# A change to a kernel

A Trainium2 kernel in raw Bass. Each change is traced through the code before it is run; then its result is given, and at the end why.

## The inputs

From the reference program:

~~~python
kernel_name = 'mk_cond_seq_d2_seqx_r4_060ba0'
~~~

The reference program's inputs, by name, type and shape:

~~~text
x: float32 [4, 512, 256]
cond_2048: float32 [4, 512]
mask_BxS_ff1: float32 [4, 512]
mask_BxS_ik0: int32 [4, 512]
L0_cond_norm_w: float32 [256]
L0_cond_norm_b: float32 [256]
L0_cond_q_w: float32 [256, 256]
L0_cond_q_b: float32 [256]
L0_cond_k_w: float32 [256, 256]
L0_cond_k_b: float32 [256]
L0_cond_v_w: float32 [256, 256]
L0_cond_v_b: float32 [256]
L0_cond_emb_w: float32 [512, 512]
L0_cond_emb_b: float32 [512]
L0_cond_sb_norm_w: float32 [256]
L0_cond_sb_norm_b: float32 [256]
L0_cond_out_w: float32 [256, 256]
L0_cond_out_b: float32 [256]
L1_cond_norm_scale: float32 [256]
L1_cond_norm_bias: float32 [256]
L1_cond_Wq: float32 [256, 256]
L1_cond_bq: float32 [256]
L1_cond_Wk: float32 [256, 256]
L1_cond_bk: float32 [256]
L1_cond_Wv: float32 [256, 256]
L1_cond_bv: float32 [256]
L1_cond_film_emb_W: float32 [512, 512]
L1_cond_film_emb_b: float32 [512]
L1_cond_film_norm_scale: float32 [256]
L1_cond_film_norm_bias: float32 [256]
L1_cond_film_out_W: float32 [256, 256]
L1_cond_film_out_b: float32 [256]
~~~

## The kernel

This version passes the check below. Parts that the changes do not touch are left out, as marked.

~~~python
import concourse.bass as bass
from concourse import mybir
from contextlib import ExitStack
F32 = mybir.dt.float32
F32R = mybir.dt.float32r
BF16 = mybir.dt.bfloat16
I32 = mybir.dt.int32
ALU = mybir.AluOpType
ACT = mybir.ActivationFunctionType
AX = mybir.AxisListType
P = 128
LN_EPS = 1e-5
MASK_PENALTY = 1e6
HIDDEN_KEY = -1e30
RSQRT_GUESS = 1597463007.0
NEWTON_STEPS = 3
ROW_MASK = 64
ROW_MAX = 96
ROWS_SCORE = 96
ROWS_SHIFTED = 98
PLACES = {
    0: [[], [("v", 0)], [], [("ye", 3), ("v", 1)]],
# ... lines 23 to 38 left out
NEXT = ("zt", "qk", "ln_next", "ls_next", "z_next")
OWN = ("v", "c", "ye", "yt")
PREPARE = ("w_late", "film_rows", "film_turn", "bias_rows", "bias_turn")
NO_PRODUCT = ("w_late", "ye", "hi_a", "hi_c", "k1e", "k1n", "ls_a", "ls_b", "ls_c", "ls_next", "ln_a", "ln_b", "ln_c", "ln_next", "z_a", "z_b", "z_c", "z_next", "softmax_q")
WITH_PRODUCT = [piece for k in range(16) for place in PLACES[k] for piece in place if piece[0] not in NO_PRODUCT]
W_BANKS = 3
BANK = {piece: i % W_BANKS for some in (True, False)
        for i, piece in enumerate(piece for piece in WITH_PRODUCT if (piece[0] in PREPARE) == some)}
def film_seq_kernel(nc, x, cond_2048, mask_BxS_ff1, mask_BxS_ik0,
# ... lines 48 to 51 left out
    B, T, D = x.shape
    E = cond_2048.shape[1]
    H, DH = 16, 16
    TT = T // P
    KC = D // P
    EC = E // P
    HG = 4
    G = H // HG
    PV_PLACE = 2
    M_BANKS = 5 - W_BANKS
    M_HEAD = 32
    LEAD = 6
    assert T == 512 and D == H * DH == 256 and B == 4 and 2 * D == E
    ctx = ExitStack()
    with ctx:
        def sb(name, shape, dt=F32, scope=ctx):
            return scope.enter_context(nc.sbuf_tensor(name, shape, dt))
        def sem(name):
            return ctx.enter_context(nc.semaphore(name))
        wh = sb("w_hi", [P, 8, KC, D], F32R)
        wl = sb("w_lo", [P, 8, KC, D], F32R)
        Q0, K0, V0, K1, Q1, V1, O0, O1 = range(8)
# ... lines 74 to 84 left out
        film_now = sb("film_now", [P, 2, 2, KC])
# ... lines 86 to 109 left out
        k1rec = sb("k1rec", [P, KC])
        three_halves = sb("three_halves", [P, TT])
        ln = {n: dict(stats=sb(f"stats_{n}", [P, TT, 6]), sum=sb(f"sum_{n}", [P, TT, 2]),
                      diff=sb(f"diff_{n}", [P, TT]), nmean=sb(f"nmean_{n}", [P, TT]), shift=sb(f"shift_{n}", [P, TT]),
                      var=sb(f"var_{n}", [P, TT]), nhalf=sb(f"nhalf_{n}", [P, TT]), y=sb(f"rstd_{n}", [P, TT]),
                      t=sb(f"newton_{n}", [P, TT])) for n in ("next", "last")}
        s_ps, m_ps, y_ps, w_ps = [
            [ctx.enter_context(nc.psum_tensor(f"{name}_ps{i}", [P, T], F32)) for i in range(count)]
            for name, count in (("s", 2), ("m", M_BANKS), ("y", 1), ("w", W_BANKS))]
        TAIL_BANKS = [(bank, None) for bank in w_ps] + [(bank, "m_red") for bank in m_ps] + [
            (bank, "exp") for bank in s_ps]
        M_COUNT = H * TT
        M_BANK = [i % M_BANKS for i in range(M_COUNT - 1)] + [1]
        M_AGO = [next(a for a in range(1, M_COUNT) if M_BANK[i - a] == M_BANK[i]) for i in range(M_COUNT)]
        VW = DH + 1
        v_heads = v_aug[:, :, 0:H * VW].rearrange("p t (h d) -> p t h d", d=VW)
        vec_in, bias_in, outb_in, emb_in = sem("vec_in"), sem("bias_in"), sem("outb_in"), sem("emb_in")
        wqk_in, wv_in, w_late_in, bias_late_in, norm_in = (
            sem("wqk_in"), sem("wv_in"), sem("w_late_in"), sem("bias_late_in"), sem("norm_in"))
# ... lines 129 to 132 left out
        PER = {}
        def batch_sem(name, per):
            s = sem(name)
            PER[name] = per
            return s
        def at(name, b, n):
            return PER[name] * b + n
        S = {name: batch_sem(name, per) for name, per in dict(
# ... lines 141 to 159 left out
        wraw = sb("wraw", [P, 3, KC, D], F32, early)
# ... lines 161 to 165 left out
        brow = sb("brow", [1, 3, D], F32, early)
# ... lines 167 to 187 left out
        film_u = (sb("film_u", [P, T]), yt_sb)
# ... lines 189 to 196 left out
        NW0, NB0, NW1, NB1, FW0, FB0, FW1, FB1 = range(0, 16, 2)
        EB = 16
        CD = 24
        MC = 40
        fcols = cols[:, FW0:FW0 + 8].rearrange("p (l w c) -> p l w c", l=2, w=2)
        def scale_col(w, c):
            n = NW0 if w in (Q0, K0, V0) else NW1
            return cols[:, n + c:n + c + 1]
        def raw(w, c):
            return wperm[:, w, c, :] if w in (Q0, K0) else wraw[:, w, c, :] if w == V0 else wraw_late[:, w - K1, c, :]
        def tiles(ap):
            return ap.rearrange("(t p) d -> p t d", p=P)
        def regroup(ap):
            return ap.rearrange("p (g h d) -> p g d h", g=G, h=HG)
        FILM_STEPS = 11
        block = ctx.enter_context(nc.Block())
        def batch_of(name, n, b, first, last):
            if name in PREPARE:
                return b if first else None
            if name in NEXT or (name == "c" and n == 0):
                return None if last else b + 1
            if name in OWN and not (name in ("ye", "yt") and n == G - 1):
                return b
            return None if first else b - 1
        def pieces(k, place, b, first, last):
            for name, n in PLACES[k][place]:
                bb = batch_of(name, n, b, first, last)
                if bb is not None:
                    yield name, n, bb
        LAST_ONLY = [(name, n) for k in range(H) for place in PLACES[k] for name, n in place
                     if name not in NEXT + OWN + PREPARE or (name in ("ye", "yt") and n == G - 1)]
        TAIL_TURN = {}
        for piece_of_tail in LAST_ONLY:
            if piece_of_tail[0] not in NO_PRODUCT:
                TAIL_TURN[piece_of_tail] = (len(TAIL_TURN) + 1) % len(TAIL_BANKS)
        def bank_of(name, n, in_tail):
            if name in NO_PRODUCT:
                return None
            return TAIL_BANKS[TAIL_TURN[name, n]][0] if in_tail else w_ps[BANK[name, n]]
        def batches(eng, step, prepared, tail):
            for k in range(H):
                step(0, k, True, False)
            prepared()
            with eng.Fori(1, B - 1) as b:
                for k in range(H):
                    step(b, k, False, False)
            for k in range(H):
                step(B - 1, k, False, True)
            tail(B - 1)
        @block.sync
        def _(sp):
            def words(ap):
                return ap.bitcast(F32)
            for i, v in enumerate((norm_w0, norm_b0, norm_w1, norm_b1)):
                sp.dma_start(nrows[KC * i:KC * i + KC, :], v.rearrange("(c p) -> c p", p=P)).then_inc(norm_in, 16)
            row = 0
            for v, n in ((film_w0, KC), (film_b0, KC), (film_w1, KC), (film_b1, KC), (emb_b0, EC), (emb_b1, EC)):
                sp.dma_start(vrows[row:row + n, :], v.rearrange("(c p) -> c p", p=P)).then_inc(vec_in, 16)
                row += n
            sp.dma_start(vrows[CD - 8:CD - 8 + B * EC, :], cond_2048.rearrange("b (k p) -> (b k) p", p=P)).then_inc(vec_in, 16)
            sp.dma_start(vrows[MC - 8:MC - 8 + B * TT, :], mask_BxS_ff1.rearrange("b (t p) -> (b t) p", p=P)).then_inc(vec_in, 16)
            sp.dma_start(hrows_i[:, :], mask_BxS_ik0.rearrange("b (t p) -> (b t) p", p=P)).then_inc(vec_in, 16)
            sp.dma_start(wraw[:, V0, :, :], v_w0.rearrange("(c p) n -> p c n", p=P)).then_inc(wv_in, 16)
            for i, w in enumerate((k_w1, q_w1, v_w1, out_w0, out_w1)):
                sp.dma_start(wraw_late[:, i, :, :], w.rearrange("(c p) n -> p c n", p=P)).then_inc(w_late_in, 16)
            for i, w in enumerate((emb_w0, emb_w1)):
                sp.dma_start(embw[:, i, :, :], w.rearrange("(c p) n -> p c n", p=P)).then_inc(emb_in, 16)
            for i, v in enumerate((out_b0, out_b1)):
                sp.dma_start(outb[:, i, :], v.rearrange("(a n) -> a n", a=1).broadcast_to([P, D])).then_inc(outb_in, 16)
            def fill_group(b, g):
                mc, part = g // 2, slice(64 * (g % 2), 64 * (g % 2) + 64)
                for stack, i, order in ((qs[g], 0, (qk_hi, qk_hi, qk_lo, qk_lo)),
                                        (ks[g], 1, (qk_hi, qk_lo, qk_hi, qk_lo))):
                    for r, src in enumerate(order):
                        sp.dma_start(words(stack[DH * r:DH * r + DH, :, :]), words(src[part, i, mc, :]))\
                          .then_inc(fill[g], 16)
                for r, src in enumerate((mrow_hi, mrow_lo)):
                    sp.dma_start(words(ks[g][ROW_MASK + r:ROW_MASK + r + 1, :, :]),
                                 words(src[:, :]).unsqueeze(1).broadcast_to([1, HG, T])).then_inc(fill[g], 16)
            def shift_rows(b, g):
                sp.wait_ge(S["c_lo"], at("c_lo", b, g + 1))
                for r, src in enumerate((crow_hi, crow_lo)):
                    dst = qs[g][ROW_MAX + r:ROW_MAX + r + 1, :, :]
                    sp.dma_start(words(dst).rearrange("a h (t p) -> a (h t) p", p=P), words(src[:, :]))\
                      .then_inc(c_in[g % 2], 16)
            def step(b, k, first, last):
                if k in (0, 7, 9, 13) and not (last and k > 0):
                    h = k + LEAD
                    sp.wait_ge(S["m_red"], at("m_red", b, TT * h + 1))
                    if first and k == 0:
                        sp.wait_ge(stack_set, 12)
                    fill_group(*{0: (b, 3), 7: (b + 1, 0), 9: (b + 1, 1), 13: (b + 1, 2)}[k])
                if k in (2, 6, 10):
                    shift_rows(b, (k + 2) // 4)
                if not last and k == 14:
                    shift_rows(b + 1, 0)
            sp.wait_ge(S["mrow_lo"], 1)
            for g in range(3):
                sp.wait_ge(stack_set, 3 * g + 3)
                sp.wait_ge(S["qk_lo"], 2 * (g // 2) + 2)
                fill_group(0, g)
            shift_rows(0, 0)
            def tail(b):
                sp.wait_ge(S["stored"], at("stored", b + 1, 16))
            batches(sp, step, lambda: None, tail)
        def newton_fused(dve, which, name, b):
            t = ln[which]
            s, done = S[name], 0
            def after(ins, count=1):
                nonlocal done
                done += count
                ins.then_inc(s, count)
                dve.wait_ge(s, at(name, b, done))
            for _ in range(NEWTON_STEPS):
                after(dve.tensor_tensor(t["t"][:, :], t["y"][:, :], t["y"][:, :], ALU.mult))
                after(dve.tensor_tensor(t["t"][:, :], t["t"][:, :], t["nhalf"][:, :], ALU.mult))
                after(dve.scalar_tensor_tensor(t["y"][:, :], t["t"][:, :], 1.5, t["y"][:, :],
                                               ALU.add, ALU.mult), 2)
            dve.tensor_tensor(t["shift"][:, :], t["nmean"][:, :], t["y"][:, :], ALU.mult).then_inc(s, 1)
        def newton(pool, which, name, b):
            t = ln[which]
            s, done = S[name], 0
            def after(ins):
                nonlocal done
                done += 1
                ins.then_inc(s, 1)
                pool.wait_ge(s, at(name, b, done))
            for _ in range(NEWTON_STEPS):
# ... lines 325 to 327 left out
                after(pool.tensor_tensor(t["y"][:, :], t["y"][:, :], t["t"][:, :], ALU.mult))
            pool.tensor_tensor(t["shift"][:, :], t["nmean"][:, :], t["y"][:, :], ALU.mult).then_inc(s, 1)
        NEWTON = 4 * NEWTON_STEPS + 1
        STATS = TT + 8
        LN_OF = {"next": ("next", x_in, x_in), "a": ("last", y0, zn), "b": ("last", x_res, zn),
                 "c": ("last", yk, zn)}
        @block.gpsimd
        def _(pool):
# ... lines 336 to 339 left out
            for i, v in enumerate((q_b0, k_b0, v_b0)):
                pool.dma_start(brow[:, i, :], v.rearrange("(a n) -> a n", a=1)).then_inc(bias_in, 16)
            def piece(name, n, b, in_tail=False):
                if name.startswith("ls_"):
                    which = name[3:]
                    pool.wait_ge(S[f"bn_{which}"], at(f"bn_{which}", b, STATS))
                    if not in_tail:
                        newton(pool, LN_OF[which][0], f"newton_{which}", b)
                if name == "z_a":
                    pool.wait_ge(S["res_in"], at("res_in", b, 16))
                    if isinstance(b, int) and b == 0:
                        pool.wait_ge(outb_in, 32)
                    pool.tensor_tensor(x_res[:, :, :], x_res[:, :, :],
                                       outb[:, 0:1, :].broadcast_to([P, TT, D]), ALU.add)\
                        .then_inc(S["res_b"], 1)
                if name == "z_b":
                    pool.wait_ge(S["z_b"], at("z_b", b, 4))
                    pool.tensor_tensor(x_res[:, :, :], x_res[:, :, :],
                                       outb[:, 1:2, :].broadcast_to([P, TT, D]), ALU.add)\
                        .then_inc(S["res_c"], 1)
                if name in ("hi_a", "hi_c") and not in_tail:
                    f = "f" + name[-1]
                    pool.wait_ge(S[f + "_hi"], at(f + "_hi", b, n + 1))
                    pool.tensor_tensor(at_lo[:, n, :], film_h[:, n, :], at_hi[:, n, :].bitcast(F32),
                                       ALU.subtract).then_inc(S[f + "_lo"], 1)
            def step(b, k, first, last):
                for place in range(4):
                    for name, n, bb in pieces(k, place, b, first, last):
                        piece(name, n, bb)
            def tail(b):
                for name, n in LAST_ONLY:
                    piece(name, n, b, True)
            def stack_rows(g):
                for i, (rows, value) in enumerate(((qs[g][ROW_MASK:ROW_MAX, :, :], 1.0),
                                                   (ks[g][ROW_MASK:ROW_MAX, :, :], 0.0),
                                                   (ks[g][ROW_MAX:ROWS_SHIFTED, :, :], 1.0))):
                    pool.memset(rows.bitcast(F32), value).then_inc(stack_set, 1)
                    pool.wait_ge(stack_set, 3 * g + i + 1)
# ... lines 378 to 400 left out
        def _(act):
            act.dma_start(x_in[:, :, :], tiles(x[0])).then_inc(S["x_in"], 16)
            for i, w in enumerate((q_w0, k_w0)):
                act.dma_start(wraw[:, i, :, :], w.rearrange("(c p) n -> p c n", p=P)).then_inc(wqk_in, 16)
            act.dma_start(mrow[:, :], mask_BxS_ff1[0:1, :]).then_inc(S["mrow_in"], 16)
            def weight_hi(w):
                for c in range(KC):
                    if w in (O0, O1):
                        act.activation(wh[:, w, c, :], raw(w, c), ACT.Copy).then_inc(w_hi_set, 1)
                    else:
                        act.activation(wh[:, w, c, :], raw(w, c), ACT.Copy, scale=scale_col(w, c)).then_inc(w_hi_set, 1)
            def piece(name, n, b, in_tail=False):
                w_now = bank_of(name, n, in_tail)
                if name == "zt":
                    if n == 0 and not (isinstance(b, int) and b == 0):
                        act.wait_ge(S["v_mm"], at("v_mm", b - 1, 2))
                    act.wait_ge(S["zt_mm"], at("zt_mm", b, n + 1))
                    act.activation(zt_hi[:, n, :], w_now[:, :], ACT.Copy).then_inc(S["zt_hi"], 1)
                elif name == "qk":
                    mc, i = n // 2, n % 2
                    if i == 0 and not (isinstance(b, int) and b == 0):
                        act.wait_ge(fill[2 * mc], 160 * b)
# ... lines 423 to 433 left out
                        act.activation(v_heads[:, t, :, 0:DH],
                                       w_now[:, D * (t % 2):D * (t % 2) + D].rearrange("p (h d) -> p h d", h=H),
                                       ACT.Copy, scale=mcol_now[:, t:t + 1]).then_inc(S["v_set"], 1)
                elif name in ("film_a", "film_c"):
                    f, layer = "f" + name[-1], 0 if name == "film_a" else 1
                    act.wait_ge(S[f + "_mm"], at(f + "_mm", b, n + 1))
                    if n == 0 and layer == 0:
                        act.wait_ge(S["film_now"], at("film_now", b, 2))
                    for which, func, dst in (("_u", ACT.Identity, film_u[n][:, :]), ("_t", ACT.Tanh, film_h[:, n, :])):
                        act.activation(dst, w_now[:, :], func, scale=film_now[:, layer, 0, n:n + 1],
                                       bias=film_now[:, layer, 1, n:n + 1]).then_inc(S[f + which], 1)
                elif name in ("hi_a", "hi_c"):
                    f = "f" + name[-1]
                    act.wait_ge(S[f + "_h"], at(f + "_h", b, n + 1))
                    act.activation(at_hi[:, n, :], film_h[:, n, :], ACT.Copy).then_inc(S[f + "_hi"], 1)
                elif name == "z1t":
                    act.wait_ge(S["z1_mm"], at("z1_mm", b, n + 1))
                    act.activation(at_hi[:, n, :], w_now[:, :], ACT.Copy).then_inc(S["z1_hi"], 1)
                elif name == "w_late":
# ... lines 453 to 467 left out
                elif name in ("z_a", "z_b", "z_c", "z_next"):
                    which = name[2:]
                    scratch, src, dst = LN_OF[which]
                    t = ln[scratch]
                    act.wait_ge(S[f"newton_{which}"], at(f"newton_{which}", b, NEWTON))
                    for i in range(TT):
                        act.activation(dst[:, i, :], src[:, i, :], ACT.Identity, scale=t["y"][:, i:i + 1],
                                       bias=t["shift"][:, i:i + 1]).then_inc(S[f"z_{which}"], 1)
                elif name == "k1n":
                    for c in range(KC):
# ... lines 478 to 492 left out
            def load_batch(b):
                if not isinstance(b, int) or b > 0:
                    act.wait_ge(S["zt_mm"], at("zt_mm", b - 1, 2))
                act.dma_start(x_in[:, :, :], tiles(x[b])).then_inc(S["x_in"], 16)
            def load_mask(b):
                if not isinstance(b, int) or b > 0:
                    act.wait_ge(fill[G - 1], 160 * b)
                act.dma_start(mrow[:, :], mask_BxS_ff1[bass.ds(b, 1), :]).then_inc(S["mrow_in"], 16)
            def load_last(b):
                act.wait_ge(S["stored"], at("stored", b, 16))
                act.dma_start(x_res[:, :, :], tiles(x[b])).then_inc(S["res_in"], 16)
                act.dma_start(hide[:, :].bitcast(I32), mask_BxS_ik0[bass.ds(b, 1), :].broadcast_to([P, T])).then_inc(S["hide_in"], 16)
            def store(b):
                act.wait_ge(S["oc_set"], at("oc_set", b, 2))
                act.dma_start(tiles(out[b]), x_res[:, :, :]).then_inc(S["stored"], 16)
            def exponentials(b, k, j):
                act.wait_ge(S["s_mm"], at("s_mm", b, HG * k + j + 1))
                if not (isinstance(b, int) and H * b + k < 2):
                    act.wait_ge(S["pv"], at("pv", b, HG * (k - 2) + j + 1))
                act.activation(probs[:, k % 2, j, :], s_ps[j % 2][:, :], ACT.Exp).then_inc(S["exp"], 1)
            def step(b, k, first, last):
                if k == 0:
                    if not last:
                        load_batch(b + 1)
                if k == 1 and not first:
                    load_last(b - 1)
                if k == 2 and not last:
                    load_mask(b + 1)
                for place in range(4):
                    exponentials(b, k, place)
                    for name, n, bb in pieces(k, place, b, first, last):
                        piece(name, n, bb)
                if k == H - 1 and not first:
                    store(b - 1)
            def tail(b):
                for name, n in LAST_ONLY:
                    piece(name, n, b, True)
                    if name == "ye":
                        load_last(b)
                store(b)
# ... lines 533 to 546 left out
            def prepared():
                act.wait_ge(w_lo_set, 16)
                act.wait_ge(film_set, FILM_STEPS)
                act.wait_ge(bias_set, 10)
                act.sem_inc(S["stored"], 16)
            batches(act, step, prepared, tail)
        @block.vector
        def _(dve):
            nm = nc.vector
            def statistics(which, b, part, wait=None):
                scratch, src, _ = LN_OF[which]
                t = ln[scratch]
                s, name, done = S[f"bn_{which}"], f"bn_{which}", 0 if part == 0 else TT
                def then(ins):
                    nonlocal done
                    done += 1
                    ins.then_inc(s, 1)
                def settled():
                    dve.wait_ge(s, at(name, b, done))
# ... lines 566 to 586 left out
            dve.memset(ones_row[:, :].bitcast(F32), 1.0).then_inc(ones_set, 1)
            statistics("next", 0, 0, lambda i: dve.wait_ge(S["x_in"], 16))
            statistics("next", 0, 1)
            dve.wait_ge(cols_mm, 1)
# ... lines 591 to 597 left out
            for i in range(2):
                dve.tensor_copy(bperm[:, i, :].rearrange("p (g d h) -> p g d h", g=G, d=DH),
                                regroup(brow[:, i, :])).then_inc(perm_set, 1)
            def weight_lo(w):
                dve.wait_ge(w_hi_set, 2 * w + 2)
                for c in range(KC):
                    if w in (O0, O1):
                        dve.tensor_tensor(wl[:, w, c, :], raw(w, c), wh[:, w, c, :].bitcast(F32), ALU.subtract)\
                           .then_inc(w_lo_set, 1)
                    else:
                        dve.scalar_tensor_tensor(wl[:, w, c, :], raw(w, c), scale_col(w, c),
                                                 wh[:, w, c, :].bitcast(F32), ALU.mult, ALU.subtract)\
                           .then_inc(w_lo_set, 1)
            def split_bias(dst, rows, ps, done):
                dve.tensor_tensor(rows, ps, rows, ALU.add).then_inc(bias_set, 1)
                dve.wait_ge(bias_set, done + 1)
                dve.tensor_copy(bias_hi[:, dst], rows).then_inc(bias_set, 1)
                dve.wait_ge(bias_set, done + 2)
                dve.tensor_tensor(bias_lo[:, dst], rows, bias_hi[:, dst].bitcast(F32), ALU.subtract)\
                   .then_inc(bias_set, 1)
            weight_lo(Q0)
            weight_lo(K0)
            def piece(name, n, b, in_tail=False):
                w_now = bank_of(name, n, in_tail)
                if name.startswith("ln_"):
                    which = name[3:]
                    ready = {"next": lambda i: dve.wait_ge(S["x_in"], at("x_in", b, 16)),
                             "a": lambda i: dve.wait_ge(S["y_set"], at("y_set", b, G)),
                             "b": lambda i: dve.wait_ge(S["oa_set"], at("oa_set", b, i // 2 + 1)),
                             "c": lambda i: dve.wait_ge(S["y1_set"], at("y1_set", b, i + 1))}[which]
                    statistics(which, b, 0, ready)
                elif name.startswith("ls_"):
                    which = name[3:]
                    statistics(which, b, 1)
                    if in_tail:
                        dve.wait_ge(S[f"bn_{which}"], at(f"bn_{which}", b, STATS))
                        newton_fused(dve, LN_OF[which][0], f"newton_{which}", b)
                elif name in ("z_a", "z_b"):
                    if name == "z_a":
                        dve.tensor_copy(film_now[:, :, 0, :].unsqueeze(3), film_s[:, :, :, bass.ds(b, 1)]).then_inc(S["film_now"], 1)
                        dve.tensor_copy(film_now[:, :, 1, :].unsqueeze(3), film_t[:, :, :, bass.ds(b, 1)]).then_inc(S["film_now"], 1)
                        dve.tensor_copy(own_now[:, :], own_key[:, bass.ds(b * TT, TT)]).then_inc(S["own"], 1)
                    else:
# ... lines 641 to 663 left out
                elif name == "yt":
                    dve.wait_ge(S["yt_mm"], at("yt_mm", b, n + 1))
                    heads = w_now[:, :].rearrange("p (t h d) -> p t h d", h=HG, d=M_HEAD)
                    dve.reciprocal(recip[:, :].rearrange("p (t h) -> p t h", h=HG), heads[:, :, :, DH])\
                       .then_inc(S["y_rec"], 1)
                    dve.wait_ge(S["y_rec"], at("y_rec", b, n + 1))
                    dst = y0[:, :, HG * DH * n:HG * DH * (n + 1)].rearrange("p t (h d) -> p t h d", h=HG)
                    dve.tensor_tensor(dst, heads[:, :, :, 0:DH],
                                      recip[:, :].rearrange("p (t h) -> p t h", h=HG).unsqueeze(3)
                                      .broadcast_to([P, TT, HG, DH]), ALU.mult).then_inc(S["y_set"], 1)
                elif name in ("film_a", "film_c"):
                    f = "f" + name[-1]
                    dve.wait_ge(S[f + "_t"], at(f + "_t", b, n + 1))
                    dve.scalar_tensor_tensor(film_h[:, n, :], film_h[:, n, :], 1.0, film_u[n][:, :],
                                             ALU.add, ALU.mult).then_inc(S[f + "_h"], 1)
                elif name in ("hi_a", "hi_c") and in_tail:
                    f = "f" + name[-1]
                    dve.wait_ge(S[f + "_hi"], at(f + "_hi", b, n + 1))
                    dve.tensor_tensor(at_lo[:, n, :], film_h[:, n, :], at_hi[:, n, :].bitcast(F32),
                                      ALU.subtract).then_inc(S[f + "_lo"], 1)
                elif name == "out_a":
                    dve.wait_ge(S["oa_mm"], at("oa_mm", b, n + 1))
                    dve.wait_ge(S["res_b"], at("res_b", b, 1))
                    xr = x_res[:, 2 * n:2 * n + 2, :].rearrange("p t d -> p (t d)")
                    dve.tensor_tensor(xr, w_now[:, :], xr, ALU.add).then_inc(S["oa_set"], 1)
                elif name == "z1t":
                    dve.wait_ge(S["z1_hi"], at("z1_hi", b, n + 1))
                    dve.tensor_tensor(at_lo[:, n, :], w_now[:, :], at_hi[:, n, :].bitcast(F32), ALU.subtract)\
                       .then_inc(S["z1_lo"], 1)
                elif name == "k1":
                    dve.wait_ge(S["k1_mm"], at("k1_mm", b, n + 1))
                    dve.wait_ge(S["hide_set"], at("hide_set", b, 1))
                    dve.scalar_tensor_tensor(k1[:, n, :], w_now[:, :], bias_cols[:, 4 + n:5 + n], hide[:, :],
                                             ALU.add, ALU.add).then_inc(S["k1_b"], 1)
                    dve.wait_ge(S["k1_b"], at("k1_b", b, n + 1))
                    dve.tensor_reduce(k1max[:, n:n + 1], k1[:, n, :], AX.X, ALU.max, negate=True)\
# ... lines 700 to 713 left out
                elif name == "film_turn":
                    dve.wait_ge(film_mm, 3)
                    dve.tensor_tensor(emb_e[:, :, :, :, :].rearrange("p l w c b -> p (l w c) b"),
                                      w_now[:, 0:32].rearrange("p (f b) -> p f b", b=B),
                                      cols[:, EB:EB + 2 * EC].unsqueeze(2).broadcast_to([P, 2 * EC, B]),
                                      ALU.add).then_inc(film_set, 1)
                    dve.wait_ge(film_set, 3)
                    for l in range(2):
# ... lines 722 to 731 left out
                        dve.scalar_tensor_tensor(film_t[:, l, :, :], emb_e[:, l, 1, :, :], 0.5, emb_q[:, l, :, :],
                                                 ALU.mult, ALU.add).then_inc(film_set, 1)
                elif name == "bias_rows":
                    dve.wait_ge(bias_late_in, 16 * 3)
# ... lines 736 to 748 left out
                elif name == "softmax_q":
                    dve.wait_ge(S["q1_exp"], at("q1_exp", b, 1))
                    dve.tensor_reduce(q1sum[:, :], q1[:, :, :].rearrange("p t (h d) -> p (t h) d", h=H),
                                      AX.X, ALU.add).then_inc(S["q1_sum"], 1)
                    dve.wait_ge(S["q1_sum"], at("q1_sum", b, 1))
                    dve.reciprocal(q1rec[:, :], q1sum[:, :]).then_inc(S["q1_rec"], 1)
# ... lines 755 to 759 left out
                elif name == "y1":
                    dve.wait_ge(S["y1_mm"], at("y1_mm", b, n + 1))
                    dve.wait_ge(S["q1_rec"], at("q1_rec", b, 1))
                    for t in (2 * n, 2 * n + 1):
                        dve.tensor_tensor(yk[:, t, :].rearrange("p (h d) -> p h d", h=H),
                                          w_now[:, D * (t % 2):D * (t % 2) + D].rearrange("p (h d) -> p h d", h=H),
                                          q1rec[:, H * t:H * t + H].unsqueeze(2).broadcast_to([P, H, DH]),
                                          ALU.mult).then_inc(S["y1_set"], 1)
                elif name == "out_c":
                    dve.wait_ge(S["oc_mm"], at("oc_mm", b, n + 1))
                    dve.wait_ge(S["res_c"], at("res_c", b, 1))
                    xr = x_res[:, 2 * n:2 * n + 2, :].rearrange("p t d -> p (t d)")
                    dve.tensor_tensor(xr, w_now[:, :], xr, ALU.add).then_inc(S["oc_set"], 1)
            def mask_row(b):
                dve.wait_ge(S["mrow_in"], at("mrow_in", b, 16))
                dve.tensor_scalar(mrow[:, :], mrow[:, :], -1.0, MASK_PENALTY, ALU.add, ALU.mult)\
                   .then_inc(S["mrow_shift"], 1)
                dve.wait_ge(S["mrow_shift"], at("mrow_shift", b, 1))
                dve.tensor_copy(mrow_hi[:, :], mrow[:, :]).then_inc(S["mrow_hi"], 1)
                dve.wait_ge(S["mrow_hi"], at("mrow_hi", b, 1))
                dve.tensor_tensor(mrow_lo[:, :], mrow[:, :], mrow_hi[:, :].bitcast(F32), ALU.subtract)\
                   .then_inc(S["mrow_lo"], 1)
            def mask_cols(b):
                dve.wait_ge(cols_set, 3)
                if not (isinstance(b, int) and b == 0):
                    dve.wait_ge(S["v_set"], at("v_set", b - 1, 4))
                dve.tensor_copy(mcol_now[:, :], cols[:, bass.ds(b * TT + MC, TT)]).then_inc(S["mcol"], 1)
            def maximum(b, h, t):
                g, j = h // HG, h % HG
                if j == 0 and t == 0 and not (isinstance(b, int) and G * b + g < 2):
                    dve.wait_ge(S["c_mm"], at("c_mm", b, g - 1))
                dve.wait_ge(S["m_mm"], at("m_mm", b, TT * h + t + 1))
                dve.tensor_reduce(negmax[:, g % 2, TT * j + t:TT * j + t + 1], m_ps[M_BANK[TT * h + t]][:, :], AX.X,
                                  ALU.max, negate=True).then_inc(S["m_red"], 1)
            def step(b, k, first, last):
                for place in range(TT):
                    if not (last and k + LEAD >= H):
                        maximum(b + (k + LEAD) // H, (k + LEAD) % H, place)
                    before = (k, place - 1) if place > 0 else (k - 1, TT - 1)
                    if before[0] >= 0:
                        for name, n, bb in pieces(*before, b, first, last):
                            piece(name, n, bb)
            def full_step(b, k, first, last):
                if k == 0:
                    mask_cols(b)
                step(b, k, first, last)
                if k == 3 and not last:
                    mask_row(b + 1)
            def tail(b):
                for name, n in LAST_ONLY:
                    piece(name, n, b, True)
            dve.wait_ge(bias_mm, 1)
            dve.wait_ge(perm_set, 4)
            bp = bperm[:, :, :].rearrange("a w d -> a (w d)")
            dve.tensor_tensor(bp, m_ps[0][0:1, :], bp, ALU.add).then_inc(bias_set, 1)
            piece("zt", 0, 0)
            piece("zt", 1, 0)
            dve.wait_ge(bias_mm, 2)
            dve.tensor_copy(bias_cols[:, 0:4], m_ps[1][:, 0:4]).then_inc(bias_set, 1)
            mask_row(0)
            for n in range(4):
                piece("qk", n, 0)
            dve.wait_ge(vec_in, 16 * 9)
            dve.tensor_scalar(hrows[:, :], hrows_i[:, :], 1.0, None, ALU.is_equal).then_inc(hid_rows, 1)
            dve.wait_ge(bias_mm, 3)
            split_bias(slice(0, D), brow[:, 2, :], s_ps[0][0:1, 0:D], 2)
            weight_lo(V0)
            dve.wait_ge(cols_mm, 3)
            dve.tensor_copy(cols[:, 8:56], y_ps[0][:, 8:56]).then_inc(cols_set, 1)
            dve.tensor_scalar(own_key[:, :], y_ps[0][:, 56:56 + B * TT], -1.0, 1.0, ALU.mult, ALU.add)\
               .then_inc(cols_set, 1)
            dve.wait_ge(cond_set, 1)
            dve.tensor_scalar(cond_h[:, :], cols[:, CD:CD + B * EC], 0.5, None, ALU.mult).then_inc(cond_set, 1)
            dve.wait_ge(cond_set, 2)
            dve.scalar_tensor_tensor(cond_s[:, :], cond_t[:, :], 1.0, cond_h[:, :], ALU.add, ALU.mult)\
# ... lines 835 to 837 left out
                    maximum(0, h, t)
                if h == HG:
                    piece("c", 0, 0)
            def prepared():
                dve.wait_ge(bias_mm, 6)
                dve.wait_ge(film_mm, 3)
            batches(dve, full_step, prepared, tail)
        @block.tensor
        def _(pe):
            free = [None] * len(TAIL_BANKS)
            def split_product(dst, lhs, rhs, extra=None, stop_all=True):
                terms = [(a, c, b2) for c in range(KC) for a, b2 in ((0, 0), (0, 1), (1, 0))]
                for i, (a, c, b2) in enumerate(terms):
                    ins = pe.matmul(dst, lhs[a](c), rhs[b2](c), start=(i == 0),
                                    stop=(i == len(terms) - 1 and extra is None))
                if extra is not None:
                    for i, row in enumerate((bias_hi, bias_lo)):
                        ins = pe.matmul(dst, ones_row[:, :], row[:, extra], start=False, stop=(i == 1))
                return ins
            def shift_product(dst, nb, w_of):
                for c in range(KC):
                    ins = pe.matmul(dst, cols[:, nb + c:nb + c + 1], w_of(c), start=(c == 0), stop=(c == KC - 1))
                ins.then_inc(bias_mm, 1)
            def weights(w, cols_of=slice(0, D)):
                return [lambda c: wh[:, w, c, cols_of], lambda c: wl[:, w, c, cols_of]]
            def tokens(hi, lo, t=None):
                s = slice(0, T) if t is None else slice(P * t, P * t + P)
                return [lambda c: hi[:, c, s], lambda c: lo[:, c, s]]
            def turn(dst, src, c, blocks_of, arrived=None):
                for t in range(TT):
                    if arrived is not None:
                        pe.wait_ge(*arrived(t))
                    ins = pe.transpose(dst[:, P * t:P * t + P], blocks_of(src, t, c), ident[:, :])
                return ins
            token_block = lambda src, t, c: src[:, t, P * c:P * c + P]
            feature_block = lambda src, t, c: src[:, c, P * t:P * t + P]
            def piece(name, n, b, in_tail=False):
                if name in NO_PRODUCT:
                    return
                bank = TAIL_TURN[name, n] if in_tail else BANK[name, n]
                w_now = bank_of(name, n, in_tail)
                if free[bank] is not None:
                    pe.wait_ge(*free[bank])
                def give(reader, b, n):
                    free[bank] = (S[reader], at(reader, b, n))
                if name == "zt":
                    turn(w_now, x_in, n, token_block, (lambda t: (S["z_next"], at("z_next", b, t + 1))) if n == 0 else None).then_inc(S["zt_mm"], 1)
                    give("zt_lo", b, n + 1)
                elif name == "qk":
                    mc, i = n // 2, n % 2
# ... lines 888 to 902 left out
                elif name == "c":
                    pe.wait_ge(S["m_red"], at("m_red", b, 16 * n + 16))
                    pe.transpose(w_now[0:HG * TT, 0:P], negmax[:, n % 2, :], ident[:, :]).then_inc(S["c_mm"], 1)
                    give("c_lo", b, n + 1)
                elif name in ("film_a", "film_c"):
                    f = "f" + name[-1]
                    z = "z_" + name[-1]
                    turn(w_now, zn, n, token_block, (lambda t: (S[z], at(z, b, t + 1))) if n == 0 else None)\
                        .then_inc(S[f + "_mm"], 1)
                    give(f + "_t", b, n + 1)
                elif name in ("out_a", "out_c"):
# ... lines 914 to 917 left out
                    for t in (2 * n, 2 * n + 1):
                        ins = split_product(w_now[:, D * (t % 2):D * (t % 2) + D], tokens(at_hi, at_lo, t),
                                            weights(w))
                    ins.then_inc(S[o + "_mm"], 1)
                    give(o + "_set", b, n + 1)
                elif name == "z1t":
# ... lines 924 to 933 left out
                elif name == "qv":
                    both = [lambda c: wh[:, Q1:V1 + 1, c, :], lambda c: wl[:, Q1:V1 + 1, c, :]]
                    split_product(w_now[:, :], tokens(at_hi, at_lo, n),
                                  both, extra=slice(D, 3 * D)).then_inc(S["qv_mm"], 1)
                    give("q1_sub", b, n + 1)
                elif name == "k1t":
# ... lines 940 to 998 left out
            def maxima_scores(b, h, t):
                g, j = h // HG, h % HG
                if t == 0 and j == 0:
                    pe.wait_ge(fill[h // HG], 160 * (b + 1))
                i = TT * h + t
                if not (isinstance(b, int) and M_COUNT * b + i < M_AGO[i]):
                    pe.wait_ge(S["m_red"], at("m_red", b, i - M_AGO[i] + 1))
                pe.matmul(m_ps[M_BANK[TT * h + t]][:, :], qs[g][0:ROWS_SCORE, j, P * t:P * t + P],
                          ks[g][0:ROWS_SCORE, j, :], start=True, stop=True).then_inc(S["m_mm"], 1)
            def scores(b, k, j):
                g, c = k // TT, k % TT
                if c == 0 and j == 0:
                    pe.wait_ge(c_in[g % 2], 32 * (2 * b + g // 2 + 1))
                if not (isinstance(b, int) and 64 * b + HG * k + j < 2):
                    pe.wait_ge(S["exp"], at("exp", b, HG * k + j - 1))
                pe.matmul(s_ps[j % 2][:, :], ks[g][0:ROWS_SHIFTED, j, P * c:P * c + P],
                          qs[g][0:ROWS_SHIFTED, j, :], start=True, stop=True).then_inc(S["s_mm"], 1)
            def products(b, k):
                g, c = k // TT, k % TT
                if c == 0 and not (isinstance(b, int) and G * b + g < 1):
                    pe.wait_ge(S["y_ev"], at("y_ev", b, g))
                if g == 0:
                    pe.wait_ge(S["v_set"], at("v_set", b, c + 1))
                for j in range(HG):
                    pe.wait_ge(S["exp"], at("exp", b, HG * k + j + 1))
                    v = VW * (HG * g + j)
                    pe.matmul(y_ps[0][M_HEAD * j:M_HEAD * j + M_HEAD, :], v_aug[:, c, v:v + M_HEAD],
                              probs[:, k % 2, j, :], start=(c == 0), stop=(c == TT - 1)).then_inc(S["pv"], 1)
            def step(b, k, first, last):
                for place in range(TT):
                    if not (last and k + LEAD >= H):
                        maxima_scores(b + (k + LEAD) // H, (k + LEAD) % H, place)
                    scores(b, k, place)
                    for name, n, bb in pieces(k, place, b, first, last):
                        piece(name, n, bb)
                    if place == PV_PLACE and (k > 0 or not first):
                        products(*((b, k - 1) if k > 0 else (b - 1, H - 1)))
            def full_step(b, k, first, last):
                if k == 0:
                    for i in range(W_BANKS):
                        free[i] = (S["m_red"], at("m_red", b, TT * LEAD + 1))
                step(b, k, first, last)
            def tail(b):
                products(b, H - 1)
                for i, (_, reader) in enumerate(TAIL_BANKS):
                    if reader is not None:
                        free[i] = (S[reader], at(reader, b, H * TT))
                for name, n in LAST_ONLY:
                    piece(name, n, b, True)
            pe.wait_ge(ident_set, 2)
            pe.wait_ge(norm_in, 16 * 4)
            pe.transpose(y_ps[0][:, 0:8], nrows[:, :], ident[0:8, 0:8]).then_inc(cols_mm, 1)
            pe.wait_ge(cols_set, 1)
            pe.wait_ge(perm_set, 2)
# ... lines 1053 to 1056 left out
            for i in range(2):
                for c in range(KC):
                    ins = pe.transpose(m_ps[1][:, 2 * i + c:2 * i + c + 1], bperm[0:1, i, P * c:P * c + P],
                                       ident[0:1, 0:1])
            ins.then_inc(bias_mm, 1)
            pe.wait_ge(w_lo_set, 4)
            for n in range(4):
                piece("qk", n, 0)
            pe.wait_ge(wv_in, 16)
            shift_product(s_ps[0][0:1, 0:D], NB0, lambda c: wraw[:, V0, c, :])
            pe.wait_ge(vec_in, 16 * 9)
            pe.transpose(y_ps[0][:, 8:56], vrows[:, :], ident[0:48, 0:48]).then_inc(cols_mm, 1)
            pe.wait_ge(hid_rows, 1)
            pe.transpose(y_ps[0][:, 56:56 + B * TT], hrows[:, :], ident[0:B * TT, 0:B * TT]).then_inc(cols_mm, 1)
            pe.wait_ge(bias_set, 5)
            pe.wait_ge(cols_set, 3)
            for h in range(LEAD):
                for t in range(TT):
                    maxima_scores(0, h, t)
                if h == HG:
                    piece("c", 0, 0)
            def prepared():
                pe.wait_ge(w_lo_set, 16)
                pe.wait_ge(film_set, FILM_STEPS)
                pe.wait_ge(bias_set, 10)
            batches(pe, full_step, prepared, tail)
_NAMES = ['x', 'cond_2048', 'mask_BxS_ff1', 'mask_BxS_ik0'] + [
# ... lines 1084 to 1087 left out
def kernel(**inputs):
# ... lines 1089 to 1094 left out
    for name in _NAMES:
        a = _np.ascontiguousarray(inputs[name])
        arrays[f"in_{name}"] = a
        args.append(nc.dram_tensor(f"in_{name}", a.shape, _mybir.dt.from_np(a.dtype), kind="ExternalInput").ap())
    result = nc.dram_tensor("out_0", inputs['x'].shape, _mybir.dt.float32, kind="ExternalOutput").ap()
# ... lines 1100 to 1103 left out
~~~

## The check

Each version is built for the chip and then run in the instruction-level simulator with its race detector on. The run must end, and the outputs must be finite and agree with the reference within bounds. A version can fail by a data race, a semaphore race, a deadlock, NaN or inf, wrong values, a read of memory that it has not written, or a refusal by the build. The simulator fills memory that was never written with NaN and refuses most reads of bytes that still belong to an earlier tile.

## Change 1, to the kernel above

~~~diff
--- before.py
+++ after.py
@@ -116,7 +116,7 @@
         s_ps, m_ps, y_ps, w_ps = [
             [ctx.enter_context(nc.psum_tensor(f"{name}_ps{i}", [P, T], F32)) for i in range(count)]
             for name, count in (("s", 2), ("m", M_BANKS), ("y", 1), ("w", W_BANKS))]
-        TAIL_BANKS = [(bank, None) for bank in w_ps] + [(bank, "m_red") for bank in m_ps] + [
+        BANKS = [(bank, None) for bank in w_ps] + [(bank, "m_red") for bank in m_ps] + [
             (bank, "exp") for bank in s_ps]
         M_COUNT = H * TT
         M_BANK = [i % M_BANKS for i in range(M_COUNT - 1)] + [1]
@@ -228,11 +228,17 @@
         TAIL_TURN = {}
         for piece_of_tail in LAST_ONLY:
             if piece_of_tail[0] not in NO_PRODUCT:
-                TAIL_TURN[piece_of_tail] = (len(TAIL_TURN) + 1) % len(TAIL_BANKS)
-        def bank_of(name, n, in_tail):
-            if name in NO_PRODUCT:
-                return None
-            return TAIL_BANKS[TAIL_TURN[name, n]][0] if in_tail else w_ps[BANK[name, n]]
+                TAIL_TURN[piece_of_tail] = (len(TAIL_TURN) + 1) % len(BANKS)
+        START_TURN = {("zt", 0): 0, ("zt", 1): 1, ("qk", 0): 2, ("qk", 1): W_BANKS + M_BANKS,
+                      ("qk", 2): 0, ("qk", 3): 1}
+        def turn_of(name, n, b, in_tail):
+            if in_tail:
+                return TAIL_TURN[name, n]
+            if name in ("zt", "qk") and isinstance(b, int) and b == 0:
+                return START_TURN[name, n]
+            return BANK[name, n]
+        def bank_of(name, n, b, in_tail):
+            return None if name in NO_PRODUCT else BANKS[turn_of(name, n, b, in_tail)][0]
         def batches(eng, step, prepared, tail):
             for k in range(H):
                 step(0, k, True, False)
@@ -410,7 +416,7 @@
                     else:
                         act.activation(wh[:, w, c, :], raw(w, c), ACT.Copy, scale=scale_col(w, c)).then_inc(w_hi_set, 1)
             def piece(name, n, b, in_tail=False):
-                w_now = bank_of(name, n, in_tail)
+                w_now = bank_of(name, n, b, in_tail)
                 if name == "zt":
                     if n == 0 and not (isinstance(b, int) and b == 0):
                         act.wait_ge(S["v_mm"], at("v_mm", b - 1, 2))
@@ -440,6 +446,8 @@
                     if n == 0 and layer == 0:
                         act.wait_ge(S["film_now"], at("film_now", b, 2))
                     for which, func, dst in (("_u", ACT.Identity, film_u[n][:, :]), ("_t", ACT.Tanh, film_h[:, n, :])):
+                        if in_tail and which == "_u":
+                            continue
                         act.activation(dst, w_now[:, :], func, scale=film_now[:, layer, 0, n:n + 1],
                                        bias=film_now[:, layer, 1, n:n + 1]).then_inc(S[f + which], 1)
                 elif name in ("hi_a", "hi_c"):
@@ -618,7 +626,7 @@
             weight_lo(Q0)
             weight_lo(K0)
             def piece(name, n, b, in_tail=False):
-                w_now = bank_of(name, n, in_tail)
+                w_now = bank_of(name, n, b, in_tail)
                 if name.startswith("ln_"):
                     which = name[3:]
                     ready = {"next": lambda i: dve.wait_ge(S["x_in"], at("x_in", b, 16)),
@@ -672,7 +680,14 @@
                                       recip[:, :].rearrange("p (t h) -> p t h", h=HG).unsqueeze(3)
                                       .broadcast_to([P, TT, HG, DH]), ALU.mult).then_inc(S["y_set"], 1)
                 elif name in ("film_a", "film_c"):
-                    f = "f" + name[-1]
+                    f, layer = "f" + name[-1], 0 if name == "film_a" else 1
+                    if in_tail:
+                        dve.wait_ge(S[f + "_mm"], at(f + "_mm", b, n + 1))
+                        dve.wait_ge(S["film_now"], at("film_now", b, 2))
+                        dve.tensor_scalar(film_u[n][:, :], w_now[:, :], film_now[:, layer, 0, n:n + 1],
+                                          film_now[:, layer, 1, n:n + 1], ALU.mult, ALU.add)\
+                           .then_inc(S[f + "_u"], 1)
+                        dve.wait_ge(S[f + "_u"], at(f + "_u", b, n + 1))
                     dve.wait_ge(S[f + "_t"], at(f + "_t", b, n + 1))
                     dve.scalar_tensor_tensor(film_h[:, n, :], film_h[:, n, :], 1.0, film_u[n][:, :],
                                              ALU.add, ALU.mult).then_inc(S[f + "_h"], 1)
@@ -822,7 +837,7 @@
             dve.wait_ge(vec_in, 16 * 9)
             dve.tensor_scalar(hrows[:, :], hrows_i[:, :], 1.0, None, ALU.is_equal).then_inc(hid_rows, 1)
             dve.wait_ge(bias_mm, 3)
-            split_bias(slice(0, D), brow[:, 2, :], s_ps[0][0:1, 0:D], 2)
+            split_bias(slice(0, D), brow[:, 2, :], m_ps[0][0:1, 0:D], 2)
             weight_lo(V0)
             dve.wait_ge(cols_mm, 3)
             dve.tensor_copy(cols[:, 8:56], y_ps[0][:, 8:56]).then_inc(cols_set, 1)
@@ -844,7 +859,7 @@
             batches(dve, full_step, prepared, tail)
         @block.tensor
         def _(pe):
-            free = [None] * len(TAIL_BANKS)
+            free = [None] * len(BANKS)
             def split_product(dst, lhs, rhs, extra=None, stop_all=True):
                 terms = [(a, c, b2) for c in range(KC) for a, b2 in ((0, 0), (0, 1), (1, 0))]
                 for i, (a, c, b2) in enumerate(terms):
@@ -874,8 +889,8 @@
             def piece(name, n, b, in_tail=False):
                 if name in NO_PRODUCT:
                     return
-                bank = TAIL_TURN[name, n] if in_tail else BANK[name, n]
-                w_now = bank_of(name, n, in_tail)
+                bank = turn_of(name, n, b, in_tail)
+                w_now = bank_of(name, n, b, in_tail)
                 if free[bank] is not None:
                     pe.wait_ge(*free[bank])
                 def give(reader, b, n):
@@ -1040,7 +1055,7 @@
                 step(b, k, first, last)
             def tail(b):
                 products(b, H - 1)
-                for i, (_, reader) in enumerate(TAIL_BANKS):
+                for i, (_, reader) in enumerate(BANKS):
                     if reader is not None:
                         free[i] = (S[reader], at(reader, b, H * TT))
                 for name, n in LAST_ONLY:
@@ -1063,7 +1078,7 @@
             for n in range(4):
                 piece("qk", n, 0)
             pe.wait_ge(wv_in, 16)
-            shift_product(s_ps[0][0:1, 0:D], NB0, lambda c: wraw[:, V0, c, :])
+            shift_product(m_ps[0][0:1, 0:D], NB0, lambda c: wraw[:, V0, c, :])
             pe.wait_ge(vec_in, 16 * 9)
             pe.transpose(y_ps[0][:, 8:56], vrows[:, :], ident[0:48, 0:48]).then_inc(cols_mm, 1)
             pe.wait_ge(hid_rows, 1)
~~~

### Trace

1. The hunks in order.
- `TAIL_BANKS` is renamed `BANKS`: indices 0-2 are `w_ps`, 3-4 `m_ps`, 5-6 `s_ps`.
- `START_TURN` and `turn_of` give batch 0's prologue pieces their own banks: zt0→0, zt1→1, qk0→2, qk1→`W_BANKS + M_BANKS` = 5 (`s_ps[0]`), qk2→0, qk3→1.
- ACT `piece`: new `bank_of` signature.
- ACT film: in the tail the `_u` activation is skipped, with its increment of `fa_u`/`fc_u`.
- DVE `piece`: new signature.
- DVE film: in the tail a `tensor_scalar` reads `w_now` (PSUM), writes `film_u[n]`, increments `f_u`.
- DVE `split_bias` reads `m_ps[0][0:1, 0:D]` instead of `s_ps[0]`.
- PE: `free` size and `bank = turn_of(...)`, tail loop renamed.
- PE: the V0 `shift_product` writes `m_ps[0][0:1, 0:D]` instead of `s_ps[0]`.

2. Do the three engines agree on banks? All call `turn_of` with the same `b`. "zt" and "qk" are in `NEXT`, so inside steps `batch_of` returns `b + 1`, never the integer 0; `START_TURN` applies in the prologue only. `TAIL_TURN` is unchanged, since `len(BANKS)` = 3+2+2 = 7 as before.

3. Prologue reuse of `w_ps`. zt0 takes bank 0 and `give("zt_lo", b, 1)`; qk2 then waits on `free[0]`. qk3 waits on `free[1]` = zt_lo 2. qk0 takes bank 2 with `free[2]` None. The `give` of "qk" (lines 888-902) and the PE prologue lines 1053-1056 are left out, so other prologue users of bank 2 are not visible. At step k=0, `free[i]` becomes `m_red` ≥ 25 for i in 0..2; that DVE reduction follows DVE's prologue `qk` pieces, and PE's maxima wait on `fill`, which follows `qk_lo`. Closed for the printed lines.

4. qk1 in `s_ps[0]`. Next writer is `scores(0, 0, 0)`: 64·0+0+0 < 2, so no `exp` wait, but `pe.wait_ge(c_in[0], 32)`. That DMA follows `sp.wait_ge(S["qk_lo"], 2 * (g // 2) + 2)`, which reaches 4 for g=2, then `shift_rows(0, 0)`. The count of 4 covers qk1's low part. In the tail `free[5]` is overwritten with `exp` ≥ at(b, 64). This reuse is ordered.

5. `m_ps[0]` as the new V0 target. The earlier reader is `dve.tensor_tensor(bp, m_ps[0][0:1, :], bp, ALU.add).then_inc(bias_set, 1)`. PE's transposes into `m_ps[1]` read `bperm`, that instruction's output; their wait sits in lines 1053-1056, left out. A printed chain also exists: PE's qk2 waits `free[0]` = zt_lo 1, incremented by DVE's `piece("zt", 0, 0)`, issued after the `bp` add. The next writer is `maxima_scores(0, 0, 0)` into `m_ps[M_BANK[0]]` = `m_ps[0]`, preceded by `pe.wait_ge(bias_set, 5)`. `split_bias(..., 2)` increments `bias_set` to 3 on the PSUM read, then 4 and 5. That wait closes the overwrite. `bias_mm` still reaches 3 at the same matmul, which has `start=(c == 0)`.

6. Legality of the new `tensor_scalar`. One tensor input from PSUM, two fp32 `[P, 1]` pointer scalars in SBUF of one dtype, SBUF output. `film_u[1]` is `yt_sb`, whose dtype is in left-out lines. `film_now` is written by DVE's own two copies in `z_a`, and `dve.wait_ge(S["film_now"], at("film_now", b, 2))` covers that read-after-write. Legal.

7. Counts of `f_u`. For batches 0..2 ACT increments twice per batch inside steps; batch 3 runs in the tail, where DVE increments instead. For n=0 the wait is at(3, 1), for n=1 at(3, 2). `PER` is in left-out lines; with two increments per batch the values are 7 and 8, and DVE's own increments reach them. No hang here.

8. Who accesses `w_now` in a tail film piece, b=3, n=0?
- PE: four transposes, `then_inc(S["fa_mm"], 1)`.
- ACT: `act.wait_ge(S[f + "_mm"], ...)`, the `film_now` wait, then the Tanh `act.activation(dst, w_now[:, :], ...)` reading all 128 partitions × 512 columns, incrementing `fa_t`.
- DVE: `dve.wait_ge(S[f + "_mm"], ...)`, the `film_now` wait, then `tensor_scalar(film_u[n], w_now[:, :], ...)` reading the same bank.
Is either read ordered against the other? DVE's `dve.wait_ge(S[f + "_t"], ...)` comes after its `tensor_scalar`. ACT has no wait on `f_u`. Both are released by the same increment of `fa_mm`. The two reads of one bank are unordered and start together.

9. Is read against read a fault? The Trainium skill, "PSUM — Partial Sum Buffer", states that two engines on one bank × quadrant at once raise `PSUM_COLLISION`, ScalarE-read with VectorE-read included, and that colliding readers mostly get wrong data. In the old code both film reads were on ACT. The printed "zt" and "z1t" pieces order DVE's read behind ACT's (`dve.wait_ge(S["z1_hi"], ...)`), whereas the new film read has no such wait. "film_a" and "film_c" are outside `NEXT + OWN + PREPARE`, so they belong to `LAST_ONLY` and the tail executes them. The conflict occurs for film_a n=0, 1 and film_c n=0, 1.

10. Release of the film bank. PE keeps `give(f + "_t", b, n + 1)`, which is ACT's Tanh completion only. DVE is now a second reader, and `f_t` says nothing of it. `TAIL_TURN` rotates through 7 banks, so the next writer is seven product pieces later. Those later pieces (out_a, z1t, k1) depend through `f_h`, `f_hi`, `f_lo` on DVE instructions that follow `dve.wait_ge(S[f + "_u"], ...)`; the order in `PLACES` is left out, so this is likely closed by chain but not shown.

11. Overwrite of `film_u[1]` = `yt_sb` by DVE. Its earlier reader is PE's "yt" piece (left out); `f_mm` is incremented by a later PE instruction, and both the old ACT write and the new DVE write wait on it. For film_c, the earlier reader of `film_u[n]` is DVE's own film_a `scalar_tensor_tensor`, with the `fc_mm` wait, itself downstream of `fa_h`, in between. No new hazard.

12. Weighing. The prologue changes close on printed waits (`bias_set` ≥ 5, `c_in`, `free`). The build should accept the new instruction, and the counts do not hang. The certain structural fault is step 8: ACT's Tanh and DVE's `tensor_scalar` read one PSUM bank with no ordering, first at tail film_a, n=0. The forecast is a PSUM bank conflict reported by the race detector; the remaining chance of a pass rests on the detector tolerating read against read.

Verdict before the run: it fails with a data race (chance of passing: 14 in 100).

### Result

The version failed with a data race.

~~~text
PsumBankConflict: PSUM bank conflict (core 0): DVE READ(w_ps2) and the earlier Activation READ(w_ps2) both use PSUM bank 7, partitions 0-31, and nothing orders them: the earlier instruction is Activation instruction #488 and engine DVE is only synchronized with Activation instructions through #487.
Prior Instruction I-1810 : ACT Activation wait:S[film_now]>=8 out=[dt.float32@k1_sb_set:[[1024, 128], [1, 512]]] in=[dt.float32@w_ps2_set:[[512, 128], [1, 512]], dt.float32@film_now_set+2:[[8, 128], [1, 1]], dt.float32@film_now_set:[[8, 128], [1, 1]], 0] func=ActivationFunctionType.Tanh  update:S[fa_t]++1
Current Instruction I-3134 : DVE TensorScalarPtr wait:S[film_now]>=8 out=[dt.float32@film_u_set:[[512, 128], [1, 512]]] in=[dt.float32@w_ps2_set:[[512, 128], [1, 512]], dt.float32@film_now_set:[[8, 128], [1, 1]], dt.float32@film_now_set+2:[[8, 128], [1, 1]]] op0=AluOpType.mult reverse0=False op1=AluOpType.add reverse1=False apply_transpose=False is_tensor_scalar_addr=False is_scalar_tensor_tensor=False is_tensor_tensor_scan=False negate_second_output=False  update:S[fa_u]++1
~~~

## Trying a fix

Step 8 found it: Activation instruction #488, the Tanh that increments `fa_t`, and DVE's `TensorScalarPtr` that increments `fa_u` both read `w_ps2`, PSUM bank 7, while DVE knows Activation only through #487. In the tail, the Tanh must wait for `f_u`, so `f_t` still releases both readers.

~~~diff
--- before.py
+++ after.py
@@ -448,4 +448,5 @@
                     for which, func, dst in (("_u", ACT.Identity, film_u[n][:, :]), ("_t", ACT.Tanh, film_h[:, n, :])):
                         if in_tail and which == "_u":
+                            act.wait_ge(S[f + "_u"], at(f + "_u", b, n + 1))
                             continue
                         act.activation(dst, w_now[:, :], func, scale=film_now[:, layer, 0, n:n + 1],
~~~

The Tanh now starts after DVE's read of the same bank, for both layers and both chunks, and PE's `give(f + "_t", b, n + 1)` then covers both readers. DVE increments `f_u` before it waits for `f_t`, so no cycle arises. The added risk is the left-out `PER` value, likely 2, which DVE's own wait already relies on, and a later conflict that this one hid. Both look small. Chance of passing: 88 in 100.

The patched version passed the check.

The run confirms that an ACT wait on `f_u` before the tail's Tanh removes the conflict and brings no deadlock; the patched version was not run on a chip. The patch cures the fault and keeps `tensor_scalar` on DVE. It gives up the overlap of the two reads, which the shared bank forbids. DVE could wait on `f_t` first in the tail instead, with PE's `give` moved to `f_u` for the tail only; that version was not run. The value of `PER` was a guess at left-out lines.

## Why change 1 failed

The rule comes from the Trainium skill, "PSUM — Partial Sum Buffer": two engines that access one bank × quadrant at the same time collide, read against read included. That page says a chip raises `PSUM_COLLISION` and colliding readers mostly get wrong data, so this could harm a chip whenever the two reads overlap in time (not run). Before the change both film reads of the bank were on ACT, and DVE read only SBUF after `f_t`.

The trace in hindsight. Steps 8 and 9 decided it, and both hold on this point. The film pair is the one that step 12 forecast, at film_a with n=0. The result settles that the detector rejects read against read and that the build accepts the `tensor_scalar`. The patched version keeps the prologue bank changes and passes with them. Steps 3, 4, 7, 10 and 11 rested partly on left-out lines, as did step 9's claim about "zt", whose DVE read is not printed. Step 5 calls its chain through `zt_lo` printed, which is too strong: DVE's "zt" piece, which would increment `zt_lo`, is left out. Step 10's doubt about the failing version was not tested alone; in the patched version the Tanh follows DVE's read, so `give(f + "_t", b, n + 1)` covers both readers.

To carry over. When one of two reads of a PSUM tile is moved to another engine to run in parallel, check that a semaphore orders the two reads; a shared wait on the producing PE instruction does not, and ScalarE and VectorE reads of one bank × quadrant collide when they run at the same time.
